# A change to a kernel

A Trainium2 kernel in raw Bass for eight cores. Each change is traced through the code before it is run; then its result is given, and at the end why.

## The inputs

From the reference program:

~~~python
kernel_name = 'mk_recurrent_d1_jaxref_1024_a8fac0'
~~~

The reference program's inputs, by name, type and shape, before any split over the cores:

~~~text
L0_attn_hidden_states: float32 [16, 2048, 1024]
L0_attn_x0_mu: float32 [1024]
L0_attn_x0_w: float32 [160, 1024]
L0_attn_x2_w: float32 [1024, 160]
L0_attn_x_bias: float32 [5, 1024]
L0_attn_r_w: float32 [512, 1024]
L0_attn_w_w1: float32 [64, 1024]
L0_attn_w_w2: float32 [512, 64]
L0_attn_w_b2: float32 [512]
L0_attn_k_w: float32 [512, 1024]
L0_attn_v_w: float32 [1024, 1024]
L0_attn_g_w: float32 [1024, 1024]
L0_attn_bonus: float32 [4, 128]
L0_attn_gn_w: float32 [1024]
L0_attn_gn_b: float32 [1024]
L0_attn_o_w: float32 [1024, 1024]
L0_ffn_w_gate: int32 [3072, 1024]
L0_ffn_w_up: int32 [3072, 1024]
L0_ffn_w_down: int32 [1024, 3072]
~~~

## The kernel

This version passes the check below. Parts that the changes do not touch are left out, as marked.

~~~python
import numpy as np
import concourse.bass as bass
import concourse.mybir as mybir
from concourse.bass_utils import run_bass_kernel_spmd
F32 = mybir.dt.float32
BF16 = mybir.dt.bfloat16
I32 = mybir.dt.int32
U8 = mybir.dt.uint8
AF = mybir.ActivationFunctionType
ALU = mybir.AluOpType
AX = mybir.AxisListType
B, L, D = 16, 2048, 1024
NCORES = 8
SPC = B // NCORES
T = 512
NMT = L // T
NST = T // 128
NC = D // 128
KD, VD, NH, DK, DV, CH = 512, 1024, 4, 128, 256, 32
GLR, LR, HHID = 64, 32, 3072
NHC = HHID // 128
EPS = 1e-5
INV127 = 1.0 / 127.0
NCH = T // CH
W33 = NCH * 33
def host_consts():
    t = np.arange(128)
    sel = np.tile((t[:, None] < t[None, :]).astype(np.uint8), (1, NH))
    sm = np.ones((128, NCH, 33), np.float32)
    sm[:, :, 0] = 0.0
    return {"c_ident": np.eye(128, dtype=np.float32), "c_sel": sel,
            "c_smask": sm.reshape(128, W33)}
def host_weights(inp):
    d = {}
    def lhsT_tiles(w):
        o, i = w.shape
        return np.ascontiguousarray(w.T.reshape(i // 128, 128, o).transpose(1, 0, 2))
    def halves(w):
        return np.stack([lhsT_tiles(w[0:512]), lhsT_tiles(w[512:1024])])
# ... lines 40 to 74 left out
WSHAPES = {
# ... lines 76 to 87 left out
N_MT = SPC * NMT
NGU = 3
IR, IW, IK, IV, IG = 0, 1, 2, 3, 4
MIX_POS = {IW: 0, IR: 1, IK: 2, IV: 3, IG: 4}
XIN_SLOT = {IW: 0, IR: 1, IK: 0, IV: 1, IG: 0}
def build_program():
    nc = bass.Bass("TRN2", target_bir_lowering=False)
    x_d = nc.dram_tensor("x", [SPC, L, D], F32, kind="ExternalInput").ap()
    out_d = nc.dram_tensor("out", [SPC, L, D], F32, kind="ExternalOutput").ap()
    wdr = {n: nc.dram_tensor(n, shp, dt, kind="ExternalInput").ap()
           for n, (shp, dt) in WSHAPES.items()}
    A = nc.alloc_sbuf_tensor
    sb_ring = A("sb_ring", [128, 4, NC, 512], BF16)
    sb_wx0 = A("sb_wx0", [128, NC, 160], BF16)
# ... lines 102 to 105 left out
    sb_gnw = A("sb_gnw", [128, D], BF16)
    sb_gnb = A("sb_gnb", [128, D], BF16)
# ... lines 108 to 117 left out
    sb_xin = A("sb_xin", [128, 2, NC, T], BF16)
# ... lines 119 to 129 left out
    sb_x5 = A("sb_x5", [128, 2, T], BF16)
# ... lines 131 to 133 left out
    sb_junk = A("sb_junk", [128, D], BF16)
# ... lines 135 to 153 left out
    z_sb = dT_f[:, 2048:3072]
    xnt = [dT_f[:, 3072:4096], sb_xntB[:]]
    x_ln = [sb_xin[:, 1].rearrange("p c t -> p (c t)")[:, 2048 * j:2048 * (j + 1)
                                                      ].bitcast(F32)
            for j in range(2)]
    res = [sb_xin[:, 0].rearrange("p c t -> p (c t)")[:, 2048 * j:2048 * (j + 1)
                                                     ].bitcast(F32)
           for j in range(2)]
    sg_sb = sb_x64[:].rearrange("p h t -> p (h t)").bitcast(F32)
    gff = sb_wc[:].rearrange("p h c j -> p (h c j)").bitcast(BF16)
    suf = sb_gate[:].rearrange("p s v -> p (s v)").bitcast(F32).rearrange(
        "p (h c j) -> p h c j", h=NH, c=NCH)
    dd4 = sb_dd[:].rearrange("p h (b c) -> p (h b) c", c=4)
    PB = [nc.alloc_psum_tensor("PB%d" % i, [128, 512], F32) for i in range(8)]
    GB = [PB[0], PB[2]]
    UB = [PB[1], PB[3]]
    PM = PB[4:8]
# ... lines 171 to 176 left out
    def S(name):
        if name not in sems:
            sems[name] = nc.alloc_semaphore(name)
        return sems[name]
    (d_id, d_cst, d_x0w, d_x2w, d_w2c, d_gn) = (
        S("d_" + n) for n in ("id", "cst", "x0w", "x2w", "w2c", "gn"))
    d_x = [S("d_x0"), S("d_x1")]
# ... lines 184 to 188 left out
    (a_stat, a_x5, a_silu, a_h1, a_q, a_k, a_we, a_exE, a_exI, a_exS, a_dd,
     a_v, a_g, a_D, a_ksT, a_ogT) = (S("a_" + n) for n in (
         "stat", "x5", "silu", "h1", "q", "k", "we", "exE", "exI", "exS", "dd",
         "v", "g", "D", "ksT", "ogT"))
    (v_init, v_xnt, v_xnT, v_xin0, v_mx, v_xin, v_h, v_qk, v_dg, v_scan, v_suf,
     v_fac, v_S, v_o, v_sel, v_bn, v_og, v_sg, v_out) = (
         S("v_" + n) for n in (
             "init", "xnt", "xnT", "xin0", "mx", "xin", "h", "qk", "dg", "scan",
             "suf", "fac", "S", "o", "sel", "bn", "og", "sg", "out"))
    (t_xn, t_gu, t_x0, t_mx, t_w1, t_r, t_k, t_w2, t_dg, t_v, t_g, t_mt, t_ks,
     t_ow, t_wd, t_D, t_og, t_O) = (S("t_" + n) for n in (
         "xn", "gu", "x0", "mx", "w1", "r", "k", "w2", "dg", "v", "g", "mt",
         "ks", "ow", "wd", "D", "og", "O"))
    p_ln, p_gn = S("p_ln"), S("p_gn")
    with nc.Block() as pre:
        @pre.sync
        def _(e):
            for s_ in sems.values():
                e.sem_clear(s_)
    def tok(it, t):
        s, m = divmod(it, NMT)
        return s, slice(m * T + t * 128, m * T + (t + 1) * 128)
    def d_unit(u):
        return (u % 4, u // 4)
    def sync_program(e):
        def load_x(it, j):
            n = 4 * it + j
            s, ts = tok(it, j)
            if n >= 2:
                e.wait_ge(v_xnt, n - 1)
            if it and j < 2:
                e.wait_ge(t_v, 8 * it)
            e.dma_start(x_ln[j % 2], x_d[s, ts, :]).then_inc(d_x[j % 2], 16)
        def load_res(it, t):
            s, ts = tok(it, t)
            if t < 2:
                e.wait_ge(t_g, 8 * (it + 1))
            else:
                e.wait_ge(d_out[t % 2], 16 * (2 * it + 1))
            e.dma_start(res[t % 2], x_d[s, ts, :]).then_inc(d_res[t % 2], 16)
        def store_out(it, t):
            s, ts = tok(it, t)
            e.wait_ge(v_out, 4 * it + t + 1)
            e.dma_start(out_d[s, ts, :], res[t % 2]).then_inc(d_out[t % 2], 16)
        load_x(0, 0)
        load_x(0, 1)
        e.dma_start(sb_x0mu[:], wdr["w_x0mu"]).then_inc(d_cst, 16)
        e.dma_start(sb_xb[:], wdr["w_xb"]).then_inc(d_cst, 16)
        e.dma_start(sb_sel[:], wdr["c_sel"]).then_inc(d_cst, 16)
        load_x(0, 2)
        load_x(0, 3)
        for it in range(N_MT):
            if it + 1 < N_MT:
                load_x(it + 1, 0)
                load_x(it + 1, 1)
            load_res(it, 0)
            load_res(it, 1)
            if it + 1 < N_MT:
                load_x(it + 1, 2)
                load_x(it + 1, 3)
            store_out(it, 0)
            load_res(it, 2)
# ... lines 251 to 256 left out
    def pool_program(e):
        def load_gu(it, hc):
            n = it * NHC + hc
            if n >= NGU:
                e.wait_ge(t_gu, n - NGU + 1)
            e.dma_start(sb_gu[:, n % NGU], wdr["w_gu"][hc],
                        max_dma_last_dim=8192).then_inc(d_gu[n % NGU], 16)
        def load_ring(slot, src):
            e.dma_start(sb_ring[:, slot], src, max_dma_last_dim=8192
                        ).then_inc(d_ring[slot], 16)
        def load_wd(it, half, g):
            k = 2 * it + half
            if k:
                if g < 3:
                    e.wait_ge(t_wd, 3 * (k - 1) + g + 1)
                else:
                    e.wait_ge(t_D, 4 * k)
            e.dma_start(sb_wd[:, 6 * g:6 * g + 6, :],
                        wdr["w_fd"][half, :, 6 * g:6 * g + 6, :],
                        max_dma_last_dim=8192).then_inc(d_wd[g], 16)
        def ln_rstd(it, j):
            n = 4 * it + j
            st = sb_ls[:, j % 2, :]
            lr = sb_lr[:, j % 2, :]
            e.wait_ge(a_stat, n + 1)
            if n >= 2:
                e.wait_ge(v_xnt, n - 1)
            e.tensor_scalar(out=lr[:, 0:1], in0=st[:, 0:1], scalar1=1.0 / D,
                            scalar2=None, op0=ALU.mult)
            e.tensor_scalar(out=lr[:, 1:2], in0=st[:, 1:2], scalar1=1.0 / D,
                            scalar2=EPS, op0=ALU.mult, op1=ALU.add)
            e.drain()
            e.tensor_tensor(out=lr[:, 2:3], in0=lr[:, 0:1], in1=lr[:, 0:1],
                            op=ALU.mult)
            e.drain()
            e.tensor_tensor(out=lr[:, 3:4], in0=lr[:, 1:2], in1=lr[:, 2:3],
                            op=ALU.subtract)
            e.drain()
            e.tensor_tensor(out=lr[:, 4:5], in0=lr[:, 3:4], in1=sb_mh[:, 0:1],
                            op=ALU.pow).then_inc(p_ln, 1)
        def gn_rstd(it, t):
            n = 4 * it + t
            e.wait_ge(v_bn, n + 1)
            if n:
                e.wait_ge(v_og, n)
            e.tensor_scalar(out=sb_ve[:], in0=sb_mv[:, :, 1], scalar1=EPS,
                            scalar2=None, op0=ALU.add)
            e.drain()
            e.tensor_tensor(out=sb_rs[:], in0=sb_ve[:], in1=sb_mh[:],
                            op=ALU.pow).then_inc(p_gn, 1)
        e.memset(sb_mh[:], -0.5)
        e.dma_start(sb_id[:], wdr["c_ident"]).then_inc(d_id, 16)
        e.dma_start(sb_wx0[:], wdr["w_x0"]).then_inc(d_x0w, 16)
        load_gu(0, 0)
        ln_rstd(0, 0)
        e.dma_start(sb_wx2[:], wdr["w_x2"]).then_inc(d_x2w, 16)
        e.dma_start(sb_ww1[:], wdr["w_w1"]).then_inc(d_x2w, 16)
        ln_rstd(0, 1)
        load_gu(0, 1)
        ln_rstd(0, 2)
        ln_rstd(0, 3)
        load_gu(0, 2)
        load_ring(0, wdr["w_r"])
        load_gu(0, 3)
        e.dma_start(sb_ww2[:], wdr["w_w2"]).then_inc(d_w2c, 16)
        e.dma_start(sb_u[:], wdr["w_u"]).then_inc(d_w2c, 16)
        e.dma_start(sb_smask[:], wdr["c_smask"]).then_inc(d_w2c, 16)
        load_gu(0, 4)
        load_ring(1, wdr["w_k"])
        load_gu(0, 5)
        load_gu(0, 6)
        load_ring(2, wdr["w_v"][0])
        load_gu(0, 7)
        load_ring(3, wdr["w_v"][1])
        load_gu(0, 8)
        load_gu(0, 9)
        e.dma_start(sb_gnw[:], wdr["w_gnw"]).then_inc(d_gn, 16)
        e.dma_start(sb_gnb[:], wdr["w_gnb"]).then_inc(d_gn, 16)
        for it in range(N_MT):
            nxt = it + 1 < N_MT
            if it:
                for hc in range(3, 10):
                    load_gu(it, hc)
                    if hc == 4:
                        e.wait_ge(t_O, 4 * it)
                        load_ring(2, wdr["w_v"][0])
                        load_ring(3, wdr["w_v"][1])
            load_gu(it, 10)
            load_gu(it, 11)
            load_gu(it, 12)
            e.wait_ge(t_r, it + 1)
            load_ring(0, wdr["w_g"][0])
            load_gu(it, 13)
            load_gu(it, 14)
            load_gu(it, 15)
            load_gu(it, 16)
            e.wait_ge(t_k, it + 1)
            load_ring(1, wdr["w_g"][1])
            for g in range(4):
                load_wd(it, 0, g)
            load_gu(it, 17)
            load_gu(it, 18)
            load_gu(it, 19)
            load_gu(it, 20)
            load_gu(it, 21)
            e.wait_ge(t_v, 8 * it + 4)
            load_ring(2, wdr["w_o"][0])
            e.wait_ge(t_v, 8 * it + 8)
            load_ring(3, wdr["w_o"][1])
            load_gu(it, 22)
            load_gu(it, 23)
            if nxt:
                ln_rstd(it + 1, 0)
                load_gu(it + 1, 0)
                load_gu(it + 1, 1)
                load_gu(it + 1, 2)
                e.wait_ge(t_g, 8 * it + 4)
                load_ring(0, wdr["w_r"])
                e.wait_ge(t_g, 8 * it + 8)
                load_ring(1, wdr["w_k"])
            for t in range(NST):
                if nxt and t < 3:
                    ln_rstd(it + 1, t + 1)
                gn_rstd(it, t)
                if t == 1:
                    for g in range(4):
                        load_wd(it, 1, g)
    def scalar_program(e):
        def ln_stat(it, j):
            n = 4 * it + j
            e.wait_ge(d_x[j % 2], 16 * (n // 2 + 1))
            if n:
                e.wait_ge(p_ln, n)
            e.activation(out=sb_junk[:], in_=x_ln[j % 2], func=AF.Copy,
                         bias=0.0, scale=1.0, accum_out=sb_ls[:, j % 2, 0:1])
            e.drain()
            e.activation(out=sb_junk[:], in_=x_ln[j % 2], func=AF.Square,
                         accum_out=sb_ls[:, j % 2, 1:2]).then_inc(a_stat, 1)
        def silu_gu(it, hc):
            p = hc % 2
            n = it * NHC + hc
            e.wait_ge(t_gu, n + 1)
            if n >= 2:
                e.wait_ge(v_h, n - 1)
            e.activation(out=sb_scr[:, p, :], in_=GB[p][:], func=AF.Silu,
                         bias=0.0, scale=INV127).then_inc(a_silu, 1)
        def silu_down(it, u):
            t, half = d_unit(u)
            e.wait_ge(t_D, 8 * it + u + 1)
            if u == 0 and it:
                e.wait_ge(v_sg, 4 * it)
            e.activation(out=gff[:, t * D + half * 512:t * D + half * 512 + 512],
                         in_=PB[u % 2][:], func=AF.Silu, bias=0.0, scale=INV127
                         ).then_inc(a_D, 1)
        def copy_ksT(it, t):
            e.wait_ge(t_ks, 4 * it + t + 1)
            e.activation(out=sb_ksT[:].rearrange("p h t -> p (h t)"),
                         in_=P_tr[:, 0:512], func=AF.Copy, bias=0.0, scale=1.0
                         ).then_inc(a_ksT, 1)
        def copy_ogT(it, t):
            n = 4 * it + t
            e.wait_ge(t_og, n + 1)
            if n:
                e.wait_ge(t_O, n)
            e.activation(out=sb_ogT[:].rearrange("p c t -> p (c t)"), in_=P_og,
                         func=AF.Copy, bias=0.0, scale=1.0).then_inc(a_ogT, 1)
        def decay_exps(it):
            for h in range(NH):
                e.wait_ge(t_w2, 4 * it + h + 1)
                if h == 0:
                    e.wait_ge(v_init, 1)
                    if it:
                        e.wait_ge(v_sg, 4 * it)
                e.activation(out=sb_wc[:, h, :, 1:33],
                             in_=PM[h][:].rearrange("p (c j) -> p c j", c=NCH),
                             func=AF.Exp).then_inc(a_we, 1)
            if it:
                e.wait_ge(t_ow, 4 * it)
# ... lines 435 to 446 left out
            for h in range(NH):
                e.wait_ge(v_suf, 4 * it + h + 1)
                e.activation(out=sb_ks[:, h, :].rearrange("p (c j) -> p c j",
                                                          c=NCH),
                             in_=suf[:, h], func=AF.Exp).then_inc(a_exS, 1)
        for j in range(NST):
            ln_stat(0, j)
        silu_gu(0, 0)
        silu_gu(0, 1)
        for it in range(N_MT):
            nxt = it + 1 < N_MT
            e.wait_ge(t_x0, it + 1)
            e.activation(out=sb_x5[:, 0, :], in_=PM[0][:], func=AF.Tanh)
            e.activation(out=sb_x5[0:32, 1, :], in_=PM[1][0:32, :],
                         func=AF.Tanh).then_inc(a_x5, 1)
            for hc in range(2, 6):
                silu_gu(it, hc)
            e.wait_ge(t_w1, it + 1)
            if it == 0:
                e.wait_ge(v_init, 1)
            e.activation(out=sb_h1[0:64, :], in_=PM[0][0:64, :], func=AF.Tanh
                         ).then_inc(a_h1, 1)
            for hc in range(6, 10):
                silu_gu(it, hc)
            if it:
                e.wait_ge(t_ow, 4 * it)
# ... lines 473 to 483 left out
            for hc in range(14, 17):
                silu_gu(it, hc)
            decay_exps(it)
            for half in range(2):
                for t in range(NST):
                    e.wait_ge(t_v, 8 * it + 4 * half + t + 1)
                    if half == 0 and t == 0 and it:
                        e.wait_ge(v_o, 4 * it)
                    e.activation(out=sb_v[:, t, half * 512:half * 512 + 512],
                                 in_=PM[t][:], func=AF.Copy, bias=0.0, scale=1.0
                                 ).then_inc(a_v, 1)
            for hc in range(17, 24):
                silu_gu(it, hc)
            if nxt:
                ln_stat(it + 1, 0)
            for half in range(2):
                if half == 1:
                    copy_ksT(it, 0)
                for t in range(NST):
                    e.wait_ge(t_g, 8 * it + 4 * half + t + 1)
                    e.activation(out=sb_gate[:, t, half * 512:half * 512 + 512],
                                 in_=PM[t][:], func=AF.Silu).then_inc(a_g, 1)
            for t in range(NST):
                if nxt and t < 3:
                    ln_stat(it + 1, t + 1)
                if t >= 2:
# ... lines 510 to 520 left out
    def vector_program(e):
        def make_h(it, hc):
            p = hc % 2
            n = it * NHC + hc
            e.wait_ge(a_silu, n + 1)
            if hc == 0 and it:
                e.wait_ge(t_D, 8 * it)
            e.scalar_tensor_tensor(out=sb_hall[:, hc, :], in0=UB[p][:],
                                   scalar=INV127, in1=sb_scr[:, p, :],
                                   op0=ALU.mult, op1=ALU.mult).then_inc(v_h, 1)
        def ln_xnt(it, j):
            n = 4 * it + j
            e.wait_ge(p_ln, n + 1)
            if n >= 2:
                e.wait_ge(t_xn, n - 1)
            e.tensor_scalar(out=xnt[j % 2], in0=x_ln[j % 2],
                            scalar1=sb_lr[:, j % 2, 0:1], op0=ALU.subtract,
                            scalar2=sb_lr[:, j % 2, 4:5], op1=ALU.mult
                            ).then_inc(v_xnt, 1)
        def copy_xnT(it, j):
            n = 4 * it + j
            e.wait_ge(t_xn, n + 1)
            if j == 0 and it:
                e.wait_ge(t_gu, NHC * it)
            e.tensor_copy(out=sb_xnT[:, :, j * 128:(j + 1) * 128],
                          in_=P_tr.rearrange("p (c t) -> p c t", c=NC)
                          ).then_inc(v_xnT, 1)
        def shift_and_xin0(it):
# ... lines 549 to 568 left out
            e.tensor_tensor(out=sb_xin[:, 1], in0=sb_xin[:, 1], in1=sb_xnT[:],
                            op=ALU.add).then_inc(v_xin0, 1)
        def mix_half(it, n, half):
            k = MIX_POS[n]
            p = XIN_SLOT[n]
            for j in range(4):
                c = 4 * half + j
                e.wait_ge(t_mx, 40 * it + 8 * k + c + 1)
                if c == 0:
                    if n == IW:
                        if it:
                            e.wait_ge(t_g, 8 * it)
                            e.wait_ge(d_out[0], 32 * it)
                            e.wait_ge(d_out[1], 32 * it)
                    elif n == IR:
                        e.wait_ge(t_x0, it + 1)
                    elif n == IK:
                        e.wait_ge(t_w1, it + 1)
                    elif n == IV:
                        e.wait_ge(t_r, it + 1)
                    else:
                        e.wait_ge(t_k, it + 1)
                e.scalar_tensor_tensor(out=sb_xin[:, p, c, :], in0=PM[j][:],
                                       scalar=sb_xb[:, n, c:c + 1],
                                       in1=sb_dT[:, c, :], op0=ALU.add,
                                       op1=ALU.mult).then_inc(v_mx, 1)
            e.drain()
            c0 = 4 * half
            e.tensor_tensor(out=sb_xin[:, p, c0:c0 + 4, :],
                            in0=sb_xin[:, p, c0:c0 + 4, :],
                            in1=sb_xnT[:, c0:c0 + 4, :], op=ALU.add
                            ).then_inc(v_xin, 1)
        def bcast(g):
            return g.unsqueeze(2).broadcast_to([128, NH * NCH, CH])
        def chunks(x):
            return x[:].rearrange("p h (c j) -> p (h c) j", j=CH)
        def flat(x):
            return x[:].rearrange("p h t -> p (h t)")
        def qk_product(it):
            e.wait_ge(a_q, 4 * it + 4)
            e.wait_ge(a_k, 4 * it + 4)
            if it:
                e.wait_ge(t_mt, 4 * it)
            e.tensor_tensor(out=flat(sb_x64), in0=flat(sb_q), in1=flat(sb_k),
                            op=ALU.mult).then_inc(v_qk, 1)
        def clear_pads(it):
            e.memset(sb_wc[:, :, :, 0:1], 0.0)
        def copy_diag(it):
            e.wait_ge(t_dg, it + 1)
            e.tensor_copy(out=sb_diag[:], in_=PM[3][:, 0:16]).then_inc(v_dg, 1)
        def factors(it):
            for h in range(NH):
                e.wait_ge(a_we, 4 * it + h + 1)
                if it == 0:
                    e.wait_ge(d_w2c, 48)
                w1d = sb_wc[:, h].rearrange("p c j -> p (c j)")
                e.tensor_tensor_scan(out=w1d, data0=sb_smask[:], data1=w1d,
                                     initial=0.0, op0=ALU.mult, op1=ALU.add
                                     ).then_inc(v_scan, 1)
            e.drain()
            if it:
                e.wait_ge(t_og, 4 * it)
            for h in range(NH):
                e.tensor_tensor(out=suf[:, h], in0=sb_wc[:, h, :, 1:33],
                                in1=sb_wc[:, h, :, 32:33].broadcast_to(
                                    [128, NCH, 32]),
                                op=ALU.subtract).then_inc(v_suf, 1)
            e.wait_ge(a_exE, 4 * it + 4)
            e.tensor_tensor(out=flat(sb_q), in0=flat(sb_q), in1=flat(sb_qt),
                            op=ALU.mult)
            e.wait_ge(a_exI, 4 * it + 4)
            e.tensor_tensor(out=flat(sb_ke), in0=flat(sb_ke), in1=flat(sb_k),
                            op=ALU.mult)
            e.wait_ge(a_dd, it + 1)
            e.tensor_copy(out=sb_Gp[:, :, 1:2], in_=dd4[:, :, 0:1])
            e.tensor_copy(out=sb_Gs[:, :, 2:3], in_=dd4[:, :, 3:4])
            e.tensor_copy(out=sb_G64[:, :, 0:1], in_=dd4[:, :, 1:2])
            e.tensor_copy(out=sb_G64[:, :, 3:4], in_=dd4[:, :, 2:3])
            e.tensor_tensor(out=sb_Gp[:, :, 2:3], in0=dd4[:, :, 0:1],
                            in1=dd4[:, :, 1:2], op=ALU.mult)
            e.tensor_tensor(out=sb_Gs[:, :, 1:2], in0=dd4[:, :, 2:3],
                            in1=dd4[:, :, 3:4], op=ALU.mult)
            e.drain()
            e.tensor_tensor(out=sb_Gp[:, :, 3:4], in0=sb_Gp[:, :, 2:3],
                            in1=dd4[:, :, 2:3], op=ALU.mult)
            e.tensor_tensor(out=sb_Gs[:, :, 0:1], in0=sb_Gs[:, :, 1:2],
                            in1=dd4[:, :, 1:2], op=ALU.mult)
            e.tensor_tensor(out=sb_GS[:].unsqueeze(2), in0=sb_Gp[:, :, 2:3],
                            in1=sb_Gs[:, :, 1:2], op=ALU.mult)
            e.wait_ge(a_exS, 4 * it + 4)
            e.tensor_tensor(out=flat(sb_k), in0=flat(sb_k), in1=flat(sb_ks),
                            op=ALU.mult)
            e.drain()
            def half_blocks(x, half):
                return x[:].rearrange("p h (b f j) -> p (h b) f j", f=2, j=64
                                      )[:, :, half, :].rearrange(
                                          "p b (c j) -> p b c j", j=CH)
            for half, src in ((0, sb_k), (1, sb_q)):
                e.tensor_tensor(out=half_blocks(sb_x64, half),
                                in0=half_blocks(src, half),
                                in1=sb_G64[:, :, 2 * half:2 * half + 2
                                           ].unsqueeze(3).broadcast_to(
                                               [128, NH * NST, 2, CH]),
                                op=ALU.mult)
            e.tensor_tensor(out=chunks(sb_qt), in0=chunks(sb_q),
                            in1=bcast(sb_Gp[:].rearrange("p b c -> p (b c)")),
                            op=ALU.mult)
            e.tensor_tensor(out=chunks(sb_ks), in0=chunks(sb_k),
                            in1=bcast(sb_Gs[:].rearrange("p b c -> p (b c)")),
                            op=ALU.mult).then_inc(v_fac, 1)
        def select_scores(it, t):
            e.wait_ge(t_mt, 4 * it + t + 1)
            if it == 0 and t == 0:
                e.wait_ge(d_cst, 48)
            e.copy_predicated(out=sb_mt[:].rearrange("p h t -> p (h t)"),
                              mask=sb_sel[:], data=P_mt[:]).then_inc(v_sel, 1)
        def update_state(it, t):
            e.wait_ge(t_ow, 4 * it + t + 1)
            for h in range(NH):
                e.scalar_tensor_tensor(
                    out=sb_S[:, h, :], in0=sb_S[:, h, :],
                    scalar=sb_GS[:, 4 * h + t:4 * h + t + 1],
                    in1=P_w[h // 2][:, 256 * (h % 2):256 * (h % 2) + 256],
                    op0=ALU.mult, op1=ALU.add)
            e.drain()
            e.tensor_copy(out=sb_Sb[:].rearrange("p h v -> p (h v)"),
                          in_=sb_S[:].rearrange("p h v -> p (h v)")
                          ).then_inc(v_S, 1)
        def evac_o(it, t):
            for h in range(NH):
                i = e.scalar_tensor_tensor(
                    out=o_sb[:, 256 * h:256 * h + 256],
                    in0=sb_v[:, t, 256 * h:256 * h + 256],
                    scalar=sb_diag[:, 4 * t + h:4 * t + h + 1],
                    in1=P_o[h // 2][:, 256 * (h % 2):256 * (h % 2) + 256],
                    op0=ALU.mult, op1=ALU.add)
            i.then_inc(v_o, 1)
        def group_norm(it, t):
# ... lines 707 to 713 left out
            i.then_inc(v_bn, 1)
            e.wait_ge(p_gn, n + 1)
            for h in range(NH):
                e.tensor_scalar(out=z_sb[:, 256 * h:256 * h + 256],
# ... lines 718 to 721 left out
            if n == 0:
                e.wait_ge(d_gn, 32)
            e.tensor_tensor(out=z_sb, in0=z_sb, in1=sb_gnw[:], op=ALU.mult)
            e.drain()
            e.tensor_tensor(out=z_sb, in0=z_sb, in1=sb_gnb[:], op=ALU.add)
            e.drain()
            e.wait_ge(a_g, 8 * it + 8)
            e.tensor_tensor(out=sb_gate[:, t, :], in0=z_sb, in1=sb_gate[:, t, :],
                            op=ALU.mult).then_inc(v_og, 1)
        def output(it, t):
            if t >= 2:
                e.drain()
            e.wait_ge(t_O, 4 * it + t + 1)
            e.wait_ge(a_D, 8 * it + 5 + t)
            for half in range(2):
                i = e.tensor_tensor(
# ... lines 738 to 740 left out
                    op=ALU.mult)
            i.then_inc(v_sg, 1)
            e.drain()
            e.wait_ge(d_res[t % 2], 16 * (2 * it + t // 2 + 1))
            e.tensor_tensor(out=res[t % 2], in0=res[t % 2], in1=sg_sb[:, :],
                            op=ALU.add).then_inc(v_out, 1)
        e.memset(sb_h1[64:65, :], 1.0)
        e.memset(sb_mt[:].rearrange("p h t -> p (h t)"), 0.0)
        e.memset(sb_Gp[:].rearrange("p b c -> p (b c)"), 1.0)
        e.memset(sb_Gs[:].rearrange("p b c -> p (b c)"), 1.0)
        e.memset(sb_G64[:].rearrange("p b c -> p (b c)"), 1.0)
        e.drain().then_inc(v_init, 1)
        for j in range(NST):
            ln_xnt(0, j)
            copy_xnT(0, j)
        shift_and_xin0(0)
        make_h(0, 0)
        make_h(0, 1)
        for it in range(N_MT):
            nxt = it + 1 < N_MT
            make_h(it, 2)
            mix_half(it, IW, 0)
            make_h(it, 3)
            mix_half(it, IW, 1)
            make_h(it, 4)
            make_h(it, 5)
            mix_half(it, IR, 0)
            make_h(it, 6)
            make_h(it, 7)
            mix_half(it, IR, 1)
            make_h(it, 8)
            make_h(it, 9)
            make_h(it, 10)
            mix_half(it, IK, 0)
            make_h(it, 11)
            mix_half(it, IK, 1)
            make_h(it, 12)
            make_h(it, 13)
            qk_product(it)
            clear_pads(it)
            make_h(it, 14)
            copy_diag(it)
            mix_half(it, IV, 0)
            make_h(it, 15)
            mix_half(it, IV, 1)
            make_h(it, 16)
            factors(it)
            make_h(it, 17)
            make_h(it, 18)
            make_h(it, 19)
            mix_half(it, IG, 0)
            make_h(it, 20)
            mix_half(it, IG, 1)
            make_h(it, 21)
            make_h(it, 22)
            make_h(it, 23)
            if nxt:
                ln_xnt(it + 1, 0)
            select_scores(it, 0)
            for t in range(NST):
                update_state(it, t)
                evac_o(it, t)
# ... lines 803 to 818 left out
    def tensor_program(e):
        def xn_transpose(it, j):
# ... lines 821 to 831 left out
            i.then_inc(t_xn, 1)
        def gate_up(it, hc):
            p = hc % 2
            n = it * NHC + hc
            sl = n % NGU
            e.wait_ge(d_gu[sl], 16 * (n // NGU + 1))
            if hc < 2:
                e.wait_ge(v_xnT, 4 * (it + 1))
                if it:
                    e.wait_ge(a_D, 8 * it)
                    e.wait_ge(v_sel, 4 * it)
            else:
                e.wait_ge(v_h, n - 1)
            for c in range(NC):
                e.matmul(GB[p][:], sb_gu[:, sl, 0, c, :], sb_xnT[:, c, :],
                         start=(c == 0), stop=(c == NC - 1))
            for c in range(NC):
                i = e.matmul(UB[p][:], sb_gu[:, sl, 1, c, :], sb_xnT[:, c, :],
                             start=(c == 0), stop=(c == NC - 1))
            i.then_inc(t_gu, 1)
        def mix_matmul(it, n, c):
            k = MIX_POS[n]
            if c >= 4:
                e.wait_ge(v_mx, 40 * it + 8 * k + c - 3)
            if n < 4:
                i = e.matmul(PM[c % 4][:],
                             sb_wx2[32 * n:32 * n + 32, 0, c * 128:(c + 1) * 128],
                             sb_x5[32 * n:32 * n + 32, 0, :], start=True,
                             stop=True, tile_position=(32 * n, 0))
            else:
                i = e.matmul(PM[c % 4][:],
                             sb_wx2[0:32, 1, c * 128:(c + 1) * 128],
                             sb_x5[0:32, 1, :], start=True, stop=True,
                             tile_position=(0, 0))
            i.then_inc(t_mx, 1)
        def mix_second_half(it, n):
            for c in range(4, 8):
                mix_matmul(it, n, c)
        def wait_xin(it, n):
            e.wait_ge(v_xin, 10 * it + 2 * MIX_POS[n] + 2)
        def scores(it, t):
            if t == 0:
# ... lines 874 to 898 left out
        def ks_transpose(it, t):
            if t == 0:
                e.wait_ge(v_h, NHC * (it + 1))
            elif it + 1 < N_MT:
                e.wait_ge(v_xnT, 4 * (it + 1) + t)
            else:
                e.wait_ge(a_ksT, 4 * it + t)
            for h in range(NH):
                i = e.transpose(P_tr[:, h * 128:(h + 1) * 128],
                                sb_ks[:, h, 128 * t:128 * t + 128], sb_id[:])
            i.then_inc(t_ks, 1)
        def out_and_kv(it, t):
            e.wait_ge(v_sel, 4 * it + t + 1)
            e.wait_ge(a_ksT, 4 * it + t + 1)
            if t == 0:
                e.wait_ge(a_g, 8 * it + 8)
            else:
                e.wait_ge(v_S, 4 * it + t)
                e.wait_ge(v_o, 4 * it + t)
                if t == 3:
                    e.wait_ge(v_sg, 4 * it + 1)
            for h in range(NH):
                po = P_o[h // 2][:, 256 * (h % 2):256 * (h % 2) + 256]
                vv = sb_v[:, t, h * 256:(h + 1) * 256]
                e.matmul(po, sb_mt[:, h, :], vv, start=True, stop=False,
                         skip_group_check=True)
                e.matmul(po, sb_qt[:, h, 128 * t:128 * t + 128], sb_Sb[:, h, :],
                         start=False, stop=True, skip_group_check=True)
            for h in range(NH):
                pw = P_w[h // 2][:, 256 * (h % 2):256 * (h % 2) + 256]
                i = e.matmul(pw, sb_ksT[:, h, :],
                             sb_v[:, t, h * 256:(h + 1) * 256],
                             start=True, stop=True, skip_group_check=True)
            i.then_inc(t_ow, 1)
        def down_first(it, u):
            t, half = d_unit(u)
            if u >= 2:
                e.wait_ge(a_D, 8 * it + u - 1)
            for hc in range(12):
                if hc % 6 == 0 and t == 0:
                    e.wait_ge(d_wd[hc // 6], 16 * (2 * it + half + 1))
                i = e.matmul(PB[u % 2][:], sb_hall[:, hc, 128 * t:128 * t + 128],
                             sb_wd[:, hc, :], start=(hc == 0), stop=False,
                             skip_group_check=True)
                if t == 3 and hc % 6 == 5:
                    i.then_inc(t_wd, 1)
        def down_second(it, u):
            t, half = d_unit(u)
            for hc in range(12, NHC):
                if hc % 6 == 0 and t == 0:
                    e.wait_ge(d_wd[hc // 6], 16 * (2 * it + half + 1))
                i = e.matmul(PB[u % 2][:], sb_hall[:, hc, 128 * t:128 * t + 128],
                             sb_wd[:, hc, :], start=False, stop=(hc == NHC - 1),
                             skip_group_check=True)
                if t == 3 and hc == 17:
                    i.then_inc(t_wd, 1)
            i.then_inc(t_D, 1)
        def og_transpose(it, t):
            s = min(t + 2, 3)
            e.wait_ge(v_og, 4 * it + t + 1)
            e.wait_ge(v_S, 4 * it + s + 1)
            if t == 3:
                e.wait_ge(a_ogT, 4 * it + 3)
            for c in range(NC):
                i = e.transpose(P_og[:, c * 128:(c + 1) * 128],
                                sb_gate[:, t, c * 128:(c + 1) * 128], sb_id[:])
            i.then_inc(t_og, 1)
        def out_proj(it, t):
            e.wait_ge(a_ogT, 4 * it + t + 1)
            e.wait_ge(v_o, 4 * it + min(t + 2, 3) + 1)
            if t == 3:
                e.wait_ge(v_sg, 4 * it + 3)
            elif t == 2:
                e.wait_ge(v_sg, 4 * it + 2)
            for half in range(2):
                e.wait_ge(d_ring[2 + half], 16 * (2 * it + 2))
                for c in range(NC):
                    i = e.matmul(P_o[half][:], sb_ogT[:, c, :],
                                 sb_ring[:, 2 + half, c, :], start=(c == 0),
                                 stop=(c == NC - 1), skip_group_check=True)
            i.then_inc(t_O, 1)
        for j in range(NST):
            xn_transpose(0, j)
        gate_up(0, 0)
        gate_up(0, 1)
        for it in range(N_MT):
            nxt = it + 1 < N_MT
            e.wait_ge(v_xin0, it + 1)
            if it == 0:
                e.wait_ge(d_x0w, 16)
            else:
                e.wait_ge(v_sg, 4 * it)
            for c in range(NC):
                e.matmul(PM[0][:], sb_wx0[:, c, 0:128], sb_xin[:, 1, c, :],
                         start=(c == 0), stop=(c == NC - 1))
            for c in range(NC):
                i = e.matmul(PM[1][0:32, :], sb_wx0[:, c, 128:160],
                             sb_xin[:, 1, c, :], start=(c == 0),
                             stop=(c == NC - 1))
            i.then_inc(t_x0, 1)
            gate_up(it, 2)
            e.wait_ge(a_x5, it + 1)
            if it == 0:
                e.wait_ge(d_x2w, 32)
            for c in range(4):
                mix_matmul(it, IW, c)
            gate_up(it, 3)
            mix_second_half(it, IW)
            gate_up(it, 4)
            wait_xin(it, IW)
            for c in range(NC):
                i = e.matmul(PM[0][0:64, :], sb_ww1[:, c, :], sb_xin[:, 0, c, :],
                             start=(c == 0), stop=(c == NC - 1))
            i.then_inc(t_w1, 1)
            gate_up(it, 5)
            e.wait_ge(a_h1, it + 1)
            for c in range(4):
                mix_matmul(it, IR, c)
            gate_up(it, 6)
            gate_up(it, 7)
            mix_second_half(it, IR)
            gate_up(it, 8)
            gate_up(it, 9)
            wait_xin(it, IR)
            e.wait_ge(d_ring[0], 16 * (2 * it + 1))
            for kt in range(4):
                for c in range(NC):
                    i = e.matmul(PM[kt][:],
                                 sb_ring[:, 0, c, kt * 128:(kt + 1) * 128],
                                 sb_xin[:, 1, c, :], start=(c == 0),
                                 stop=(c == NC - 1))
            i.then_inc(t_r, 1)
# ... lines 1031 to 1052 left out
            for t in range(NST):
                for h in range(NH):
                    i = e.matmul(PM[3][:, 4 * t + h:4 * t + h + 1],
                                 sb_x64[:, h, 128 * t:128 * t + 128],
                                 sb_u[:, h:h + 1], start=True, stop=True,
                                 skip_group_check=True)
            i.then_inc(t_dg, 1)
            for c in range(4):
                if c == 3:
                    e.wait_ge(v_dg, it + 1)
                mix_matmul(it, IV, c)
            gate_up(it, 15)
            mix_second_half(it, IV)
            gate_up(it, 16)
            wait_xin(it, IV)
            for h in range(NH):
                i = e.matmul(PM[h][:], sb_ww2[:, 128 * h:128 * h + 128],
                             sb_h1[:], start=True, stop=True)
                i.then_inc(t_w2, 1)
            gate_up(it, 17)
            gate_up(it, 18)
            for half in range(2):
                e.wait_ge(d_ring[2 + half], 16 * (2 * it + 1))
                for t in range(NST):
                    if half == 0:
                        e.wait_ge(a_we, 4 * it + t + 1)
                    else:
                        e.wait_ge(a_v, 8 * it + t + 1)
                    for c in range(NC):
                        i = e.matmul(PM[t][:],
                                     sb_xin[:, 1, c, 128 * t:128 * t + 128],
                                     sb_ring[:, 2 + half, c, :], start=(c == 0),
                                     stop=(c == NC - 1))
                    i.then_inc(t_v, 1)
            gate_up(it, 19)
            for c in range(4):
# ... lines 1089 to 1096 left out
            for half in range(2):
# ... lines 1098 to 1101 left out
                for t in range(NST):
                    if half == 1:
                        e.wait_ge(a_g, 8 * it + t + 1)
                    for c in range(NC):
                        i = e.matmul(PM[t][:],
# ... lines 1107 to 1148 left out
        src = wts[nm] if nm in wts else cons[nm]
# ... lines 1150 to 1155 left out
    res = run_bass_kernel_spmd(nc, in_maps, core_ids=list(range(NCORES)))
# ... lines 1157 to 1159 left out
~~~

## The check

Each version is built for the chip and then run in the instruction-level simulator with its race detector on. The run must end, and the outputs must be finite and agree with the reference within bounds. A version can fail by a data race, a semaphore race, a deadlock, NaN or inf, wrong values, a read of memory that it has not written, or a refusal by the build. The simulator fills memory that was never written with NaN and refuses most reads of bytes that still belong to an earlier tile.

## Change 1, to the kernel above

~~~diff
--- before.py
+++ after.py
@@ -159,6 +159,7 @@
     res = [sb_xin[:, 0].rearrange("p c t -> p (c t)")[:, 2048 * j:2048 * (j + 1)
                                                      ].bitcast(F32)
            for j in range(2)]
+    x_first = x_ln + res
     sg_sb = sb_x64[:].rearrange("p h t -> p (h t)").bitcast(F32)
     gff = sb_wc[:].rearrange("p h c j -> p (h c j)").bitcast(BF16)
     suf = sb_gate[:].rearrange("p s v -> p (s v)").bitcast(F32).rearrange(
@@ -199,7 +200,9 @@
      t_ow, t_wd, t_D, t_og, t_O) = (S("t_" + n) for n in (
          "xn", "gu", "x0", "mx", "w1", "r", "k", "w2", "dg", "v", "g", "mt",
          "ks", "ow", "wd", "D", "og", "O"))
-    p_ln, p_gn = S("p_ln"), S("p_gn")
+    p_ln, p_gn, p_mean, p_msq, p_var, p_ve = (
+        S("p_" + n) for n in ("ln", "gn", "mean", "msq", "var", "ve"))
+    d_xp = [S("d_xp0"), S("d_xp1")]
     with nc.Block() as pre:
         @pre.sync
         def _(e):
@@ -214,10 +217,14 @@
         def load_x(it, j):
             n = 4 * it + j
             s, ts = tok(it, j)
-            if n >= 2:
+            if it == 0:
+                e.dma_start(x_first[j], x_d[s, ts, :]).then_inc(
+                    d_x[j] if j < 2 else d_xp[j - 2], 16)
+                return
+            if j < 2:
+                e.wait_ge(t_v, 8 * it)
+            else:
                 e.wait_ge(v_xnt, n - 1)
-            if it and j < 2:
-                e.wait_ge(t_v, 8 * it)
             e.dma_start(x_ln[j % 2], x_d[s, ts, :]).then_inc(d_x[j % 2], 16)
         def load_res(it, t):
             s, ts = tok(it, t)
@@ -230,13 +237,11 @@
             s, ts = tok(it, t)
             e.wait_ge(v_out, 4 * it + t + 1)
             e.dma_start(out_d[s, ts, :], res[t % 2]).then_inc(d_out[t % 2], 16)
-        load_x(0, 0)
-        load_x(0, 1)
+        for j in range(NST):
+            load_x(0, j)
         e.dma_start(sb_x0mu[:], wdr["w_x0mu"]).then_inc(d_cst, 16)
         e.dma_start(sb_xb[:], wdr["w_xb"]).then_inc(d_cst, 16)
         e.dma_start(sb_sel[:], wdr["c_sel"]).then_inc(d_cst, 16)
-        load_x(0, 2)
-        load_x(0, 3)
         for it in range(N_MT):
             if it + 1 < N_MT:
                 load_x(it + 1, 0)
@@ -284,14 +289,15 @@
             e.tensor_scalar(out=lr[:, 0:1], in0=st[:, 0:1], scalar1=1.0 / D,
                             scalar2=None, op0=ALU.mult)
             e.tensor_scalar(out=lr[:, 1:2], in0=st[:, 1:2], scalar1=1.0 / D,
-                            scalar2=EPS, op0=ALU.mult, op1=ALU.add)
-            e.drain()
+                            scalar2=EPS, op0=ALU.mult, op1=ALU.add
+                            ).then_inc(p_mean, 1)
+            e.wait_ge(p_mean, n + 1)
             e.tensor_tensor(out=lr[:, 2:3], in0=lr[:, 0:1], in1=lr[:, 0:1],
-                            op=ALU.mult)
-            e.drain()
+                            op=ALU.mult).then_inc(p_msq, 1)
+            e.wait_ge(p_msq, n + 1)
             e.tensor_tensor(out=lr[:, 3:4], in0=lr[:, 1:2], in1=lr[:, 2:3],
-                            op=ALU.subtract)
-            e.drain()
+                            op=ALU.subtract).then_inc(p_var, 1)
+            e.wait_ge(p_var, n + 1)
             e.tensor_tensor(out=lr[:, 4:5], in0=lr[:, 3:4], in1=sb_mh[:, 0:1],
                             op=ALU.pow).then_inc(p_ln, 1)
         def gn_rstd(it, t):
@@ -300,63 +306,68 @@
             if n:
                 e.wait_ge(v_og, n)
             e.tensor_scalar(out=sb_ve[:], in0=sb_mv[:, :, 1], scalar1=EPS,
-                            scalar2=None, op0=ALU.add)
-            e.drain()
+                            scalar2=None, op0=ALU.add).then_inc(p_ve, 1)
+            e.wait_ge(p_ve, n + 1)
             e.tensor_tensor(out=sb_rs[:], in0=sb_ve[:], in1=sb_mh[:],
                             op=ALU.pow).then_inc(p_gn, 1)
         e.memset(sb_mh[:], -0.5)
         e.dma_start(sb_id[:], wdr["c_ident"]).then_inc(d_id, 16)
+        load_gu(0, 0)
         e.dma_start(sb_wx0[:], wdr["w_x0"]).then_inc(d_x0w, 16)
-        load_gu(0, 0)
         ln_rstd(0, 0)
+        load_gu(0, 1)
+        ln_rstd(0, 1)
         e.dma_start(sb_wx2[:], wdr["w_x2"]).then_inc(d_x2w, 16)
+        ln_rstd(0, 2)
         e.dma_start(sb_ww1[:], wdr["w_w1"]).then_inc(d_x2w, 16)
-        ln_rstd(0, 1)
-        load_gu(0, 1)
-        ln_rstd(0, 2)
         ln_rstd(0, 3)
         load_gu(0, 2)
+        load_gu(0, 3)
+        load_gu(0, 4)
+        load_gu(0, 5)
+        load_gu(0, 6)
         load_ring(0, wdr["w_r"])
-        load_gu(0, 3)
+        load_gu(0, 7)
+        load_gu(0, 8)
         e.dma_start(sb_ww2[:], wdr["w_w2"]).then_inc(d_w2c, 16)
         e.dma_start(sb_u[:], wdr["w_u"]).then_inc(d_w2c, 16)
         e.dma_start(sb_smask[:], wdr["c_smask"]).then_inc(d_w2c, 16)
-        load_gu(0, 4)
+        load_gu(0, 9)
         load_ring(1, wdr["w_k"])
-        load_gu(0, 5)
-        load_gu(0, 6)
+        load_gu(0, 10)
+        load_gu(0, 11)
         load_ring(2, wdr["w_v"][0])
-        load_gu(0, 7)
+        load_gu(0, 12)
         load_ring(3, wdr["w_v"][1])
-        load_gu(0, 8)
-        load_gu(0, 9)
-        e.dma_start(sb_gnw[:], wdr["w_gnw"]).then_inc(d_gn, 16)
-        e.dma_start(sb_gnb[:], wdr["w_gnb"]).then_inc(d_gn, 16)
         for it in range(N_MT):
             nxt = it + 1 < N_MT
             if it:
-                for hc in range(3, 10):
-                    load_gu(it, hc)
-                    if hc == 4:
-                        e.wait_ge(t_O, 4 * it)
-                        load_ring(2, wdr["w_v"][0])
-                        load_ring(3, wdr["w_v"][1])
-            load_gu(it, 10)
-            load_gu(it, 11)
-            load_gu(it, 12)
+                load_gu(it, 3)
+                load_gu(it, 4)
+                e.wait_ge(t_O, 4 * it)
+                load_ring(2, wdr["w_v"][0])
+                load_gu(it, 5)
+                load_ring(3, wdr["w_v"][1])
+                for g in range(4):
+                    load_gu(it, 6 + g)
+                    load_wd(it, 0, g)
+                load_gu(it, 10)
+                load_gu(it, 11)
+                load_gu(it, 12)
+            load_gu(it, 13)
             e.wait_ge(t_r, it + 1)
             load_ring(0, wdr["w_g"][0])
-            load_gu(it, 13)
             load_gu(it, 14)
             load_gu(it, 15)
             load_gu(it, 16)
+            load_gu(it, 17)
             e.wait_ge(t_k, it + 1)
             load_ring(1, wdr["w_g"][1])
-            for g in range(4):
-                load_wd(it, 0, g)
-            load_gu(it, 17)
             load_gu(it, 18)
             load_gu(it, 19)
+            if it == 0:
+                load_wd(0, 0, 0)
+                load_wd(0, 0, 1)
             load_gu(it, 20)
             load_gu(it, 21)
             e.wait_ge(t_v, 8 * it + 4)
@@ -365,6 +376,9 @@
             load_ring(3, wdr["w_o"][1])
             load_gu(it, 22)
             load_gu(it, 23)
+            if it == 0:
+                load_wd(0, 0, 2)
+                load_wd(0, 0, 3)
             if nxt:
                 ln_rstd(it + 1, 0)
                 load_gu(it + 1, 0)
@@ -384,13 +398,18 @@
     def scalar_program(e):
         def ln_stat(it, j):
             n = 4 * it + j
-            e.wait_ge(d_x[j % 2], 16 * (n // 2 + 1))
+            if it == 0:
+                e.wait_ge(d_x[j] if j < 2 else d_xp[j - 2], 16)
+                src = x_first[j]
+            else:
+                e.wait_ge(d_x[j % 2], 16 * (n // 2))
+                src = x_ln[j % 2]
             if n:
                 e.wait_ge(p_ln, n)
-            e.activation(out=sb_junk[:], in_=x_ln[j % 2], func=AF.Copy,
+            e.activation(out=sb_junk[:], in_=src, func=AF.Copy,
                          bias=0.0, scale=1.0, accum_out=sb_ls[:, j % 2, 0:1])
             e.drain()
-            e.activation(out=sb_junk[:], in_=x_ln[j % 2], func=AF.Square,
+            e.activation(out=sb_junk[:], in_=src, func=AF.Square,
                          accum_out=sb_ls[:, j % 2, 1:2]).then_inc(a_stat, 1)
         def silu_gu(it, hc):
             p = hc % 2
@@ -456,8 +475,8 @@
         for it in range(N_MT):
             nxt = it + 1 < N_MT
             e.wait_ge(t_x0, it + 1)
-            e.activation(out=sb_x5[:, 0, :], in_=PM[0][:], func=AF.Tanh)
-            e.activation(out=sb_x5[0:32, 1, :], in_=PM[1][0:32, :],
+            e.activation(out=sb_x5[:, 0, :], in_=PM[2][:], func=AF.Tanh)
+            e.activation(out=sb_x5[0:32, 1, :], in_=PM[3][0:32, :],
                          func=AF.Tanh).then_inc(a_x5, 1)
             for hc in range(2, 6):
                 silu_gu(it, hc)
@@ -492,7 +511,10 @@
                     e.activation(out=sb_v[:, t, half * 512:half * 512 + 512],
                                  in_=PM[t][:], func=AF.Copy, bias=0.0, scale=1.0
                                  ).then_inc(a_v, 1)
-            for hc in range(17, 24):
+                if half == 0:
+                    silu_gu(it, 17)
+                    silu_gu(it, 18)
+            for hc in range(19, 24):
                 silu_gu(it, hc)
             if nxt:
                 ln_stat(it + 1, 0)
@@ -533,7 +555,8 @@
             e.wait_ge(p_ln, n + 1)
             if n >= 2:
                 e.wait_ge(t_xn, n - 1)
-            e.tensor_scalar(out=xnt[j % 2], in0=x_ln[j % 2],
+            e.tensor_scalar(out=xnt[j % 2],
+                            in0=x_ln[j % 2] if it else x_first[j],
                             scalar1=sb_lr[:, j % 2, 0:1], op0=ALU.subtract,
                             scalar2=sb_lr[:, j % 2, 4:5], op1=ALU.mult
                             ).then_inc(v_xnt, 1)
@@ -658,6 +681,9 @@
             e.wait_ge(a_exS, 4 * it + 4)
             e.tensor_tensor(out=flat(sb_k), in0=flat(sb_k), in1=flat(sb_ks),
                             op=ALU.mult)
+            make_h(it, 17)
+            make_h(it, 18)
+        def cross_factors(it):
             e.drain()
             def half_blocks(x, half):
                 return x[:].rearrange("p h (b f j) -> p (h b) f j", f=2, j=64
@@ -764,8 +790,8 @@
             mix_half(it, IW, 1)
             make_h(it, 4)
             make_h(it, 5)
+            make_h(it, 6)
             mix_half(it, IR, 0)
-            make_h(it, 6)
             make_h(it, 7)
             mix_half(it, IR, 1)
             make_h(it, 8)
@@ -785,8 +811,7 @@
             mix_half(it, IV, 1)
             make_h(it, 16)
             factors(it)
-            make_h(it, 17)
-            make_h(it, 18)
+            cross_factors(it)
             make_h(it, 19)
             mix_half(it, IG, 0)
             make_h(it, 20)
@@ -910,9 +935,7 @@
         def out_and_kv(it, t):
             e.wait_ge(v_sel, 4 * it + t + 1)
             e.wait_ge(a_ksT, 4 * it + t + 1)
-            if t == 0:
-                e.wait_ge(a_g, 8 * it + 8)
-            else:
+            if t:
                 e.wait_ge(v_S, 4 * it + t)
                 e.wait_ge(v_o, 4 * it + t)
                 if t == 3:
@@ -920,12 +943,16 @@
             for h in range(NH):
                 po = P_o[h // 2][:, 256 * (h % 2):256 * (h % 2) + 256]
                 vv = sb_v[:, t, h * 256:(h + 1) * 256]
+                if t == 0:
+                    e.wait_ge(a_g, 8 * it + 5 + h // 2)
                 e.matmul(po, sb_mt[:, h, :], vv, start=True, stop=False,
                          skip_group_check=True)
                 e.matmul(po, sb_qt[:, h, 128 * t:128 * t + 128], sb_Sb[:, h, :],
                          start=False, stop=True, skip_group_check=True)
             for h in range(NH):
                 pw = P_w[h // 2][:, 256 * (h % 2):256 * (h % 2) + 256]
+                if t == 0:
+                    e.wait_ge(a_g, 8 * it + 7 + h // 2)
                 i = e.matmul(pw, sb_ksT[:, h, :],
                              sb_v[:, t, h * 256:(h + 1) * 256],
                              start=True, stop=True, skip_group_check=True)
@@ -987,12 +1014,12 @@
             if it == 0:
                 e.wait_ge(d_x0w, 16)
             else:
-                e.wait_ge(v_sg, 4 * it)
+                e.wait_ge(a_ogT, 4 * it)
             for c in range(NC):
-                e.matmul(PM[0][:], sb_wx0[:, c, 0:128], sb_xin[:, 1, c, :],
+                e.matmul(PM[2][:], sb_wx0[:, c, 0:128], sb_xin[:, 1, c, :],
                          start=(c == 0), stop=(c == NC - 1))
             for c in range(NC):
-                i = e.matmul(PM[1][0:32, :], sb_wx0[:, c, 128:160],
+                i = e.matmul(PM[3][0:32, :], sb_wx0[:, c, 128:160],
                              sb_xin[:, 1, c, :], start=(c == 0),
                              stop=(c == NC - 1))
             i.then_inc(t_x0, 1)
@@ -1000,21 +1027,23 @@
             e.wait_ge(a_x5, it + 1)
             if it == 0:
                 e.wait_ge(d_x2w, 32)
+            else:
+                e.wait_ge(v_sg, 4 * it)
             for c in range(4):
                 mix_matmul(it, IW, c)
             gate_up(it, 3)
             mix_second_half(it, IW)
             gate_up(it, 4)
+            gate_up(it, 5)
             wait_xin(it, IW)
             for c in range(NC):
                 i = e.matmul(PM[0][0:64, :], sb_ww1[:, c, :], sb_xin[:, 0, c, :],
                              start=(c == 0), stop=(c == NC - 1))
             i.then_inc(t_w1, 1)
-            gate_up(it, 5)
+            gate_up(it, 6)
             e.wait_ge(a_h1, it + 1)
             for c in range(4):
                 mix_matmul(it, IR, c)
-            gate_up(it, 6)
             gate_up(it, 7)
             mix_second_half(it, IR)
             gate_up(it, 8)
@@ -1064,13 +1093,14 @@
             gate_up(it, 15)
             mix_second_half(it, IV)
             gate_up(it, 16)
-            wait_xin(it, IV)
-            for h in range(NH):
+            for h in range(NH):
+                e.wait_ge(v_mx, 40 * it + 8 * MIX_POS[IV] + 5 + h)
                 i = e.matmul(PM[h][:], sb_ww2[:, 128 * h:128 * h + 128],
                              sb_h1[:], start=True, stop=True)
                 i.then_inc(t_w2, 1)
             gate_up(it, 17)
             gate_up(it, 18)
+            wait_xin(it, IV)
             for half in range(2):
                 e.wait_ge(d_ring[2 + half], 16 * (2 * it + 1))
                 for t in range(NST):
~~~

### Trace

1. The hunks in order.
- `x_first = x_ln + res`: four 4 KiB views over `sb_xin` slots 1 and 0.
- New semaphores `p_mean`, `p_msq`, `p_var`, `p_ve`, `d_xp[0..1]`.
- `load_x`: its first trip uses four buffers, and its waits are changed.
- Sync prologue: the four x loads come first.
- `ln_rstd`, `gn_rstd`: drains become semaphore waits.
- Pool prologue and loop: DMAs into `sb_gu`, `sb_ring`, `sb_wd`, `sb_wx*` are reordered, and the `sb_gnw`, `sb_gnb` lines are removed.
- `ln_stat`, `ln_xnt`: read `x_first`, with new `d_x` counts.
- x0 projection moves from PM[0]/PM[1] to PM[2]/PM[3], with its waits.
- `silu_gu` 17 and 18 go between the v halves; `make_h` 17 and 18 go inside `factors`; `cross_factors` is split off.
- `make_h(6)` and `gate_up` 5 and 6 move.
- `out_and_kv(t=0)`: split `a_g` waits.
- w2 matmuls wait on `v_mx`, and `wait_xin(IV)` moves later.

2. x buffers. `load_x(0,0..3)` writes slot 1 halves, then slot 0 halves, each with its own semaphore. Does slot 0 get overwritten before `ln_xnt(0,3)` reads it? The printed slot 0 writers are `mix_half(0, IW, ..)`, later on the Vector queue behind t_mx, and `load_res(0,0)`, behind `t_g` 8. `shift_and_xin0` is partly left out; it too follows on Vector. Counts on `d_x[0]`: 16 after (0,0), 32 after (1,0), 48 after (1,2), 64 after (2,0). `16 * (n // 2)` gives 32 at n=4, 48 at n=6, 64 at n=8. Odd n works alike: n=5 gives 32, n=7 gives 48. The dropped `v_xnt` wait for j<2 is implied by `t_v` 8·it, since V of trip it-1 follows its normalisation. These agree.

3. Pool waits. In `ln_rstd`, the second `tensor_scalar` increments `p_mean` and the product waits `n + 1`. Is `lr[:, 0:1]`, written by the instruction before, covered? The Trainium skill's GPSIMD page says each core begins the next instruction after finishing its own share of the current one, and an instruction completes only when all eight cores have finished; completion of the second therefore implies the first, and likewise the early `memset(sb_mh)`. Calls run n = 0, 1, 2, ..., 15 once each, so counts match. `gn_rstd` does the same with `p_ve`. No stale read appears.

4. Pool queue order, trip 0. `load_gu(0,hc)` for hc≥3 waits `t_gu >= hc-2`. hc=5 needs `gate_up(0,2)`, whose predecessors need `w_x0` (issued) and `d_cst` (Sync). hc=6 needs `gate_up(0,3)`, after `d_x2w` 32 (both issued). hc=9 needs `gate_up(0,6)`, after w1. hc=12 needs `gate_up(0,9)`, before the R matmuls, and ring 0 is already issued. hc=13 needs `gate_up(0,10)`. The lines around gate_up 10 to 14 are left out; their printed weight inputs, rings 0 and 1, were issued before. hc=21 needs `gate_up(0,18)`, which precedes V on the PE. No cycle is shown.

5. `load_wd(it,0,g)` at it=1: k=2, waits `t_wd` 4, 5, 6 and `t_D` 8. Trip 0 yields three `t_wd` increments per half, six in all, and eight `t_D`. All are reachable before Pool's next loop top matters.

6. The removed lines: `e.dma_start(sb_gnw[:], wdr["w_gnw"]).then_inc(d_gn, 16)` and its `sb_gnb` twin. Are they reinserted? The new prologue ends with `load_gu(0, 12)` and `load_ring(3, wdr["w_v"][1])`. The loop's added DMA issues are `load_gu`, `load_ring`, `load_wd` only. Sync additions are only x loads. No `+` line names `sb_gnw`, `sb_gnb` or `d_gn`. The hunk offsets run consistently (+11 at line 365, +14 at 384, +19 at 456), so no unprinted insertion fits between them. `d_gn` therefore stays at 0 after the initial clear on the printed evidence.

7. The consumer is unchanged: in `group_norm`, `if n == 0: e.wait_ge(d_gn, 32)`, then `op=ALU.mult` with `sb_gnw[:]`. At (it=0, t=0) n is 0, so Vector stops there. `v_og` never reaches 1. `og_transpose(0,0)` waits `v_og >= 1` on the PE, and Pool's `gn_rstd(0,1)` waits `v_og >= 1`. `store_out(0,0)` waits `v_out >= 1` on Sync. Nothing releases them.

8. Could something fail before that? x0 at it=0 writes PM[2] and PM[3], and the Tanh reads those same banks; `a_x5` guards the IW mix. At it≥1, `a_ogT` 4·it follows `og_transpose(3)`, itself behind `v_S` 4·it, and `v_sg` now guards PM[0] before the IW mix. The definitions of P_o, P_w and P_og are left out; the waits fit P_o on PM[0:2] and P_w on PM[2:4].

9. w2: `40*it + 24 + 5 + h` is the count after IV tile c=4+h, the last reader of PM[h]: 29, 30, 31, 32 at it=0. `wait_xin(it, IV)` still precedes V. That closes it.

10. `factors`: `make_h(17)` waits `a_silu` 18. Scalar reaches `silu_gu(17)` after `decay_exps` and four v copies; those need `t_v` 4, which needs `a_we`, ring 2 and `v_xin`, all produced before Vector reaches `make_h(17)`. `silu_gu(18)` waits `v_h` 17, from `make_h(16)`. `cross_factors` begins with `e.drain()`, so `sb_k` and the `sb_G*` tiles are settled. No cycle.

11. `make_h(6)`: `a_silu` 7 follows `a_h1`, which follows `t_w1`, which of the mixes needs only IW results. `gate_up(6)` waits `v_h` 5, from `make_h(4)`. Fine.

12. `out_and_kv(t=0)`: `a_g` 5 and 6 free PM[0] and PM[1], 7 and 8 free PM[2] and PM[3], matching half 1's copies in t order, given the layout in step 8.

13. Weighing: the reorderings close, apart from places resting on left-out bank definitions. The unsatisfied `d_gn` wait is met on every schedule in the first trip's first group norm, ahead of any read of the unfilled `sb_gnw`. The forecast is a hang with Vector parked at `d_gn >= 32`.

Verdict before the run: it deadlocks (chance of passing: 3 in 100).

### Result

The version deadlocked.

~~~text
DeadlockException: Deadlock detected!
simulate(): machine quiescent with 5 timeline(s) still parked — deadlock:
  Core 0: DVE is stuck at I-3456 (EventSemaphore, just before kernel.py:750): d_gn (Sem105) is 0 and must be >= 32. Nothing found on this core adds to it.
  Core 0: PE is stuck at I-7412 (EventSemaphore, just before kernel.py:855): v_xnt (Sem140) is 5 and must be >= 6. DVE I-3465 (TensorScalarPtr, kernel.py:558) would add 1, but comes 9 instructions after I-3456, where DVE is stuck; 26 more instructions would add to it.
  Core 0: PL is stuck at I-491 (EventSemaphore, just before kernel.py:308): v_bn (Sem154) is 1 and must be >= 2. DVE I-3490 (BNStatsAggregate, kernel.py:739) would add 1, but comes 34 instructions after I-3456, where DVE is stuck; 30 more instructions would add to it.
  Core 0: SP is stuck at I-162 (EventSemaphore, just before kernel.py:228): v_xnt (Sem140) is 5 and must be >= 6. DVE I-3465 (TensorScalarPtr, kernel.py:558) would add 1, but comes 9 instructions after I-3456, where DVE is stuck; 26 more instructions would add to it.
  Core 0: ACT is stuck at I-1645 (EventSemaphore, just before kernel.py:427): t_D (Sem173) is 2 and must be >= 3. PE I-7475 (Matmult, kernel.py:977) would add 1, but comes 63 instructions after I-7412, where PE is stuck; 61 more instructions would add to it.
~~~

## Trying a fix

Steps 6 and 7 of the trace found this fault. The message confirms it: DVE waits at I-3456 for `d_gn` to reach 32, the value is 0, and nothing adds to it. The two removed `w_gnw` and `w_gnb` loads must return, 16 counts each.

~~~diff
--- before.py
+++ after.py
@@ -340,4 +340,6 @@
         load_gu(0, 12)
         load_ring(3, wdr["w_v"][1])
+        e.dma_start(sb_gnw[:], wdr["w_gnw"]).then_inc(d_gn, 16)
+        e.dma_start(sb_gnb[:], wdr["w_gnb"]).then_inc(d_gn, 16)
         for it in range(N_MT):
             nxt = it + 1 < N_MT
~~~

The two loads supply 16 + 16 = 32, exactly the unchanged wait, and fill both tiles before the first group norm reads them. They follow `load_gu(0, 12)` on the Pool queue, whose wait needs no group norm, so no cycle arises. The hang may have hidden a later race around the moved x0 projection or the split `a_g` waits, which rest partly on left-out bank definitions; their waits look sound, so a pass is likely. Chance of passing: 88 in 100.

The patched version passed the check.

The pass confirms that the two restored loads meet the `d_gn` wait and that the check finds no second fault behind the hang; the patched version was not run on a chip. This is a cure: the transfers fill the two tiles, and no line of the change is undone except the removal at fault. No run tested any reordering alone, so none is proven.

## Why change 1 failed

A wait for at least a count needs enough increments from instructions that are really issued; here the rule comes from the code and the message. Before the change, the two DMA lines in the Pool prologue protected `group_norm`. Deleting the wait alone would leave both tiles unwritten. A chip would stop there too (not run): the Trainium skill's page on debugging hangs lists an unsatisfiable set of semaphore waits as a usual cause.

The trace in hindsight. The forecast was right, and by the real cause. Steps 6 and 7 decided it.

Step 3 is false in "Calls run n = 0, 1, 2, ..., 15 once each": `N_MT` is 2 · 4 = 8 and each trip has 4 tiles, so n runs from 0 to 31. The counts still match.

Step 2 is false in its list of "The printed slot 0 writers": `XIN_SLOT` also puts IK and IG in slot 0, and `output` writes `res` there; these come later on Vector. `load_res(0, 1)` on Sync writes the other half of slot 0, behind the same `t_g` 8.

Step 7's waits exist, but PE, Pool and Sync park at earlier ones: `v_xnt` 6, `v_bn` 2 and `v_xnt` 6.

Steps 2, 4, 8, 10 and 12 leaned in part on left-out lines. The patched version's pass supports their conclusions in the simulator only.

To carry over. When a change reorders a block of DMA issues, match every removed `then_inc` line to an added one, and total each semaphore against the waits that remain, including those guarded by `if n == 0`.
